# Transformer layer with decaying Hebbian attention state and spiking feed-forward output

A Trainium2 kernel in raw Bass, and a series of changes to it. Each change is traced through the code, then its result is given.

The kernel pipelines eight batches through `iteration`, each call walking 16 slots in which batch g does attention, g-1 the output projection and up projection, g-2 the down projection and spike counts, and g+1 its first norm and projections. Each engine has its own instruction stream: SP issues the stores and most loads, PE the matmuls and transposes into eight PSUM tensors (`p_u`, `p_k`, `p_y`, `p_a`, `p_c`), ACT the copies and activations, DVE the Hebbian products, scans and reciprocals, Pool the query products and residual adds. In `project` and `up` the matmul operands are split into a high and a low part and multiplied in three passes. Only named semaphores order the engines, and most waits count increments per batch, half, tile or slot. The last batch is finished by a separate tail.

## The inputs

The reference program's inputs, by name, type and shape:

~~~text
L0_attn_x: float32 [8, 512, 256]
L0_attn_W_qkv: float32 [768, 256]
L0_attn_W_o: float32 [256, 256]
L0_attn_W_LTM: float32 [16, 16, 16]
L0_attn_V_gs: float32 [16]
L0_attn_V_T0: float32 [16]
L0_attn_beta_tau: float32 [16]
L0_attn_beta_gm: float32 [16]
L0_attn_C_ch: float32 [16]
L0_attn_gamma: float32 [16]
L0_attn_alpha_ppd: float32 [1]
L0_attn_IC_threshold: float32 [1]
L0_ffn_W_fc: float32 [1024, 256]
L0_ffn_W_proj: float32 [256, 1024]
~~~

## The kernel

This version passes the check below. Parts that the changes do not touch are left out, as marked.

~~~python
from contextlib import ExitStack
import numpy as np
import concourse.bass as bass
from concourse import mybir
F32 = mybir.dt.float32
F32R = mybir.dt.float32r
BF16 = mybir.dt.bfloat16
ALU = mybir.AluOpType
ACT = mybir.ActivationFunctionType
AX = mybir.AxisListType
B, L, D, H, DK, F = 8, 512, 256, 16, 16, 1024
P = 128
KT = D // P
HALVES = KT
HH = H // HALVES
TILES = L // P
FT = F // P
GRP = 4
SLOTS = 16
HS = SLOTS // HALVES
NS = 4
NZ = 4
NV = 8
NU = 3
LN_EPS = 1e-5
STEPS, BETA, THRESHOLD = 5, 0.9, 1.0
# ... lines 27 to 42 left out
DRIVES = spike_drives()
BELOW_ONE = float(np.nextafter(np.float32(1), np.float32(0)))
# ... lines 45 to 48 left out
def build(nc, x, w_qkv, w_o, w_fc, w_proj, w_ltm, head_params, shared_params, ident, head_mask, pick, out):
    ctx = ExitStack()
    with ctx:
        def sb(name, shape, dt=F32):
            return ctx.enter_context(nc.sbuf_tensor(name, shape, dt))
        def ps(name, shape):
            return ctx.enter_context(nc.psum_tensor(name, shape, F32))
        def sem(name):
            return ctx.enter_context(nc.semaphore(name))
# ... lines 58 to 107 left out
        v_rows = nc.dram_tensor("v_rows", (2 * HALVES, P, L), F32, kind="Internal").ap()
# ... lines 109 to 122 left out
        wfc_raw = ht[:, :, :].rearrange("p f l -> p (f l)")[:, 0:KT * F].rearrange("p (t n) -> p t n", t=KT)
        wqkv_raw = state[:, :, :, :].rearrange("p z i l -> p (z i l)")[:, 0:KT * 3 * D].rearrange(
            "p (t n) -> p t n", t=KT)
        p_u = [ps(f"p_u{i}", [P, L]) for i in range(NU)]
        p_k = ps("p_k", [P, L])
        p_y = ps("p_y", [P, L])
        p_a = ps("p_a", [P, L])
        p_c = [ps(f"p_c{i}", [P, L]) for i in range(2)]
        S = {name: sem(name) for name in """
            x_in wv_in wkq_in params_in tables_in weights_in again_in out_done
            setup_ready setup_exp wv_high wv_low wk_high wk_low wq_high wq_low wide_high wide_low
            halves_set ones_ready wv_mean wv_centred wkq_mean wkq_centred wide_mean wide_copied wide_centred wo_mean wo_centred tables_done setup_step
            n1_stats n1_sum n1_mean n1_var n1_dev n1_step n1_done  xt_turned xt_done xt_high xt_low
            k_proj k_sq k_var k_dev k_rdev k_spread k_scale k_done k_bank  v_proj v_done  q_proj q_done
            v_out hebb_done state_done prod_done sum_done y_done
            o_proj o_done n2_var n2_dev n2_step n2_done x1_done
            n3_var n3_dev n3_step n3_done  x1_turned x1t_done x1t_high x1t_low
            up_done relu_done h_done down_done yf_done
            sign_done count_done spk_done n4_stats n4_mean n4_var n4_dev n4_step n4_offset n4_done pool_step res_done
# ... lines 142 to 144 left out
        def at(value):
            return max(value, 0) if isinstance(value, int) else value
        def run(iteration):
# ... lines 148 to 152 left out
            iteration(B - 1, True, True, True, False)
        def tokens(u):
            return slice(u * P, (u + 1) * P)
        def heads_inside(a):
# ... lines 157 to 159 left out
        def heads_last(w):
            return w.rearrange("p (c e h) -> p c h e", h=HH, e=DK)
        def by_tile(a, b):
            return a[b * L:(b + 1) * L, :].rearrange("(u p) d -> p u d", p=P)
        LAST = B - 1
        def pair_cols(pair):
            return slice(2 * pair * P, 2 * (pair + 1) * P)
        def part(bank, i):
            return bank[:, i * D:(i + 1) * D]
        turn_bank = [p_a, p_y]
        TAIL_SET = {2: 1, 3: 2, 4: 1}
        up_bank = [p_u[2], p_k, p_u[0], p_u[1]]
        down_bank = [p_a, p_y, p_u[2], p_k]
        PASSES = ((0, 0), (0, 1), (1, 0))
        block = ctx.enter_context(nc.Block())
        @block.sync
        def _(sp):
            w_rows = w_qkv.rearrange("(t p) n -> p t n", p=P)
            sp.dma_start(xa[:, :, :], by_tile(x, 0)).then_inc(S["x_in"], 16)
            sp.dma_start(ident_sb[:, :], ident).then_inc(S["tables_in"], 16)
            sp.dma_start(wqkv_raw[:, :, 2 * D:3 * D], w_rows[:, :, 2 * D:3 * D]).then_inc(S["wv_in"], 16)
            sp.dma_start(wqkv_raw[:, :, 0:2 * D], w_rows[:, :, 0:2 * D]).then_inc(S["wkq_in"], 16)
            sp.dma_start(wfc_raw, w_fc.rearrange("(t p) n -> p t n", p=P)).then_inc(S["weights_in"], 16)
            sp.dma_start(wo_sb[:, :, :], w_o.rearrange("(t p) n -> p t n", p=P)).then_inc(S["weights_in"], 16)
            sp.dma_start(wproj_sb[:, :, :], w_proj.rearrange("(t p) n -> p t n", p=P)).then_inc(S["weights_in"], 16)
            def load_x(b):
                sp.wait_ge(S["xt_turned"], at(KT * b))
                sp.dma_start(xa[:, :, :], by_tile(x, b)).then_inc(S["x_in"], 16)
            def store_v(b, half):
                sp.wait_ge(S["v_done"], at(2 * b + half + 1))
                sp.dma_start(v_rows[(2 * b + half) % 4], vf[:, half, :]).then_inc(S["v_out"], 16)
            def spread_v(b, s):
                half, features = step_features(s)
                if s % HS == 0:
                    sp.wait_ge(S["v_out"], 16 * (2 * b + half + 1))
                for i, d in enumerate(features):
                    n = 2 * (SLOTS * b + s) + i
                    sp.wait_ge(S["hebb_done"], at(n - NV + 1))
                    rows = v_rows[(2 * b + half) % 4, d * HH:(d + 1) * HH, :]
                    sp.dma_start(vrep[:, n % NV, :], rows.unsqueeze(0).broadcast_to([DK, HH, L])).then_inc(
                        v_in[n % NV], 16)
            def store_out(b):
                sp.wait_ge(S["res_done"], at(b + 1))
                sp.dma_start(by_tile(out, b), x1[b % 2][:, :, :]).then_inc(S["out_done"], 16)
            def load_again(b):
                sp.wait_ge(S["out_done"], at(16 * (b - 1)))
                sp.dma_start(x1[b % 2][:, :, :], by_tile(x, b)).then_inc(S["again_in"], 16)
            load_x(1)
            store_v(0, 0)
            for g in range(B):
                for s in range(SLOTS):
                    spread_v(g, s)
                    if s == 4: store_v(g, 1)
                    if s == 2 and g >= 3: store_out(g - 3)
                    if s == 5 and g >= 1: load_again(g - 1)
                    if s == 6 and g == LAST:
                        sp.wait_ge(S["xt_turned"], KT * B)
                        sp.dma_start(xa[:, :, :], by_tile(x, LAST)).then_inc(S["again_in"], 16)
                    if s == 13 and g < B - 1: store_v(g + 1, 0)
                    if s == 12 and g < B - 2: load_x(g + 2)
            store_out(B - 3)
            store_out(B - 2)
            for u in range(TILES):
                if u < TILES - 1:
                    sp.wait_ge(S["tail_sum"], u + 1)
                else:
                    sp.wait_ge(S["tail_res"], 1)
                row = LAST * L + u * P
                sp.dma_start(out[row:row + P, :], xa[:, u, :]).then_inc(S["out_done"], 16)
            sp.wait_ge(S["out_done"], 16 * (LAST + TILES))
        @block.tensor
        def _(pe):
            def turn_x(b, t):
# ... lines 233 to 237 left out
                last.then_inc(S["xt_turned"], 1)
            def project(b, first_col, done, bank=p_a):
                for t in range(KT):
                    for i, j in PASSES:
                        last = pe.matmul(bank[:, :], wqkv_s[:, i, t, first_col:first_col + P], xt[:, j, t, :],
                                         start=(t == i == j == 0), stop=(t == KT - 1 and i == 1))
                last.then_inc(S[done], 1)
            def project_v(b, half):
                pe.wait_ge(S["xt_low"], at(KT * (b + 1)))
                pe.wait_ge(S["k_done"], at(2 * b + half))
                if half == 0: pe.wait_ge(S["x1t_done"], at(KT * (b - 1)))
                project(b, 2 * D + half * P, "v_proj")
            def project_k(b, half):
                pe.wait_ge(S["v_done"], at(2 * b + half + 1))
                project(b, D + half * P, "k_proj")
            def project_q(b, half):
                pe.wait_ge(S["k_dev"], at(2 * b + half + 1))
                project(b, half * P, "q_proj")
            def key_variance(b, half):
                pe.wait_ge(S["k_sq"], at(2 * b + half + 1))
                for u in range(TILES):
                    last = pe.matmul(p_a[:, u * HH:(u + 1) * HH], ksq[:, u * P:(u + 1) * P], mean_sb[:, :],
                                     start=True, stop=True)
                last.then_inc(S["k_var"], 1)
            def key_scale(b, half):
                pe.wait_ge(S["k_spread"], at(2 * b + half + 1))
                if b > 0 or half > 0: pe.wait_ge(S["q_done"], 2 * b + half + 1)
                for u in range(TILES):
                    scale = krx[:, u, :, :].rearrange("p e h -> p (e h)")
                    last = pe.transpose(p_a[:, tokens(u)], scale, ident_sb[:, :])
                last.then_inc(S["k_scale"], 1)
# ... lines 269 to 286 left out
            def project_out(b, t):
                pe.wait_ge(S["relu_done"], at(FT * b - 1 + t))
                pe.wait_ge(S["y_done"], at(2 * (b + 1)))
                for i in range(2):
                    for half in range(HALVES):
                        last = pe.matmul(p_c[(t + 1) % 2][:, i * D:(i + 1) * D], yt[:, half, tokens(2 * t + i)],
                                         wo_sb[:, half, :], start=(half == 0), stop=(half == HALVES - 1))
                last.then_inc(S["o_proj"], 1)
            def down(b, u, next_too):
                if u == 0: pe.wait_ge(S["h_done"], at(FT * (b + 1)))
                if u < 2 and next_too: pe.wait_ge(S["o_done"], at(2 * (b + 1) + u + 1))
                if u >= 2: pe.wait_ge(S["yf_done"], at(TILES * b + u - 1))
                for f in range(FT):
                    last = pe.matmul(p_c[(u + 1) % 2][:, 0:D], ht[:, f, tokens(u)], wproj_sb[:, f, :],
                                     start=(f == 0), stop=(f == FT - 1))
                last.then_inc(S["down_done"], 1)
            def count_spikes(b, pair):
                pe.wait_ge(S["sign_done"], at(2 * b + pair + 1))
                pe.wait_ge(S["yf_done"], at(TILES * b + 3 + pair))
                for j in range(STEPS):
                    last = pe.matmul(p_c[(pair + 1) % 2][:, :], ident_b[:, :], sign[:, pair, j, :, :],
                                     start=(j == 0), stop=(j == STEPS - 1))
                last.then_inc(S["count_done"], 1)
            def turn_x1(b, t):
                pe.wait_ge(S["n3_done"], at(TILES * (b + 1)))
                pe.wait_ge(S["k_done"], min(2 * (b + 2), 2 * B))
                pe.wait_ge(S["xt_done"], min(KT * (b + 3), KT * B))
                pe.wait_ge(S["x1t_done"], at(KT * b + t))
                for u in range(TILES):
                    last = pe.transpose(p_a[:, tokens(u)], oo[:, u, t * P:(t + 1) * P], ident_sb[:, :])
                last.then_inc(S["x1_turned"], 1)
            def up(b, f):
                pe.wait_ge(S["x1t_low"], at(KT * (b + 1)))
                pe.wait_ge(S["relu_done"], at(FT * b + f - 1))
                if b == LAST - 1 and f == 1:
                    pe.wait_ge(S["yf_done"], TILES * b)
                elif f < 2:
                    pe.wait_ge(S["spk_done"], at(2 * (b - 1) + f + 1))
                for t in range(KT):
                    for i, j in PASSES:
                        last = pe.matmul(p_c[(f + 1) % 2][:, :], wfc_s[:, i, t, f * P:(f + 1) * P], x1t[:, j, t, :],
                                         start=(t == i == j == 0), stop=(t == KT - 1 and i == 1))
                last.then_inc(S["up_done"], 1)
            def up_first_pair(b):
                for f in range(2):
                    pe.wait_ge(S["relu_done"], at(FT * b + f - 1))
                    if f == 1:
                        pe.wait_ge(S["yf_done"], TILES * b)
                    else:
                        pe.wait_ge(S["spk_done"], 2 * (b - 1) + 1)
                    for t in range(KT):
                        pe.wait_ge(S["x1t_high"], KT * b + t + 1)
                        for i in range(2):
                            pe.matmul(p_c[(f + 1) % 2][:, :], wfc_s[:, i, t, f * P:(f + 1) * P], x1t[:, 0, t, :],
                                      start=(t == i == 0), stop=False)
                pe.wait_ge(S["x1t_low"], KT * (b + 1))
                for f in range(2):
                    for t in range(KT):
                        last = pe.matmul(p_c[(f + 1) % 2][:, :], wfc_s[:, 0, t, f * P:(f + 1) * P], x1t[:, 1, t, :],
                                         start=False, stop=(t == KT - 1))
                    last.then_inc(S["up_done"], 1)
            def count_last():
                pe.wait_ge(S["sign_done"], 2 * (LAST - 1))
                pe.wait_ge(S["x1t_high"], KT * LAST)
                for j in range(STEPS):
                    last = pe.matmul(p_a[:, :], ident_b[:, :], sign[:, 1, j, :, :], start=(j == 0),
                                     stop=(j == STEPS - 1))
                last.then_inc(S["count_done"], 1)
            def column_means(bank, src, done):
                for t in range(KT):
                    last = pe.matmul(bank, ones_sb[:, :], src[:, t, :], start=(t == 0), stop=(t == KT - 1))
                last.then_inc(S[done], 1)
            pe.wait_ge(S["ones_ready"], 1)
            pe.wait_ge(S["wv_in"], 16)
            column_means(p_u[0][:, 0:D], wqkv_raw[:, :, 2 * D:3 * D], "wv_mean")
            pe.wait_ge(S["wkq_in"], 16)
            column_means(p_u[1][:, 0:2 * D], wqkv_raw[:, :, 0:2 * D], "wkq_mean")
            pe.wait_ge(S["tables_in"], 32)
            turn_x(0, 0)
            turn_x(0, 1)
# ... lines 367 to 375 left out
            def iteration(g, now, before, two_before, after):
                b, b1, b2 = g + 1, g - 1, g - 2
                for s in range(SLOTS):
                    if g == 0 and s == 1:
                        pe.wait_ge(S["weights_in"], 48)
                        pe.wait_ge(S["v_done"], 1)
                        column_means(p_c[0][:, :], wfc_raw[:, :, 0:L], "wide_mean")
# ... lines 383 to 385 left out
                        pe.wait_ge(S["wo_centred"], 1)
                        pe.wait_ge(S["wide_centred"], 2)
                    if g == 1 and s == 9: pe.wait_ge(S["wide_low"], 4)
                    if g == 0 and s == 4: pe.wait_ge(S["tables_done"], 1)
                    if before and s in (0, 1): sums(b1, 6 + s)
                    if now and s >= 4 and s % 2 == 0: sums(g, (s - 4) // 2)
                    if now:
                        if s == 0: project_v(g, 1)
                        if s == 1: project_k(g, 1)
                        if s == 2: key_variance(g, 1)
                    if before and s == 2:
                        project_out(b1, 0)
                        project_out(b1, 1)
                    if now and s == 3: project_q(g, 1)
                    if after and s == 6: turn_x(b, 0)
                    if now and s == 4: key_scale(g, 1)
                    if two_before and 3 <= s < 7: down(b2, s - 3, before)
                    if after:
                        if s == 7: turn_x(b, 1)
# ... lines 405 to 414 left out
                    if before and after:
                        if s == 10: up(b1, 0)
                        if s == 11:
                            up(b1, 1)
                            key_variance(b, 0)
                            up(b1, 2)
                        if s == 13:
                            up(b1, 3)
                            up(b1, 4)
                            key_scale(b, 0)
                        if s == 14: up(b1, 5)
                        if s == 15:
                            up(b1, 6)
                            up(b1, 7)
                    if not after:
                        if s == 10: up_first_pair(b1)
                        if 11 <= s < 14:
                            up(b1, 2 * (s - 10))
                            up(b1, 2 * (s - 10) + 1)
                        if s == 14:
                            count_last()
                            down(b1, 0, False)
            run(iteration)
# ... lines 438 to 480 left out
        def _(act):
            act.dma_start(wt[:, :], heads_inside(w_ltm)).then_inc(S["params_in"], 16)
            act.dma_start(hp[:, :, :].rearrange("p n t -> p (n t)"),
                          heads_inside(head_params.rearrange("p n t -> p (n t)"))).then_inc(S["params_in"], 16)
            act.dma_start(shp[:, :], shared_params).then_inc(S["params_in"], 16)
            act.dma_start(mask_sb[:, :], heads_inside(head_mask)).then_inc(S["tables_in"], 16)
            act.wait_ge(S["setup_ready"], 1)
            nc.scalar.activation(zt[:, :], absv[:, :], ACT.Exp, scale=-1.0).then_inc(S["setup_exp"], 1)
            def deviation(n, b):
                act.wait_ge(S[f"n{n}_var"], at(b + 1))
                eps = eps_sb[:, 0:1] if n < 4 else eps_sb[:, 2:3] if b == LAST - 1 else eps_sb[:, 1:2]
                nc.scalar.activation(dev[n - 1][:, :], squares[n][:, :], ACT.Sqrt, bias=eps, scale=1.0 / D).then_inc(
                    S[f"n{n}_dev"], 1)
            def total_x(b):
                act.wait_ge(S["x_in"], 16 * (b + 1))
                for u in range(TILES):
                    last = nc.scalar.activation(passed[:, u, :], xa[:, u, :], ACT.Identity, accum_out=total[1][:, u:u + 1])
                last.then_inc(S["n1_sum"], 1)
                act.wait_ge(S["n1_sum"], b)
                nc.scalar.activation(minus_mean_x[b % 3][:, :], total[1][:, :], ACT.Identity, scale=-1.0 / D).then_inc(
                    S["n1_mean"], 1)
# ... lines 502 to 507 left out
            def norm(n, b, src, dst, used, count):
                act.wait_ge(S[f"n{n}_step"], at(b + 1))
                act.wait_ge(S[used], at(count))
                for u in range(TILES):
                    nc.scalar.activation(dst[:, u, :], src[:, u, :], ACT.Identity,
                                         scale=rdev[n - 1][:, u:u + 1]).then_inc(S[f"n{n}_done"], 1)
            def norm4(b):
                act.wait_ge(S["n4_offset"], at(b + 1))
                for u in range(TILES):
                    nc.scalar.activation(spk[:, u, :], spk[:, u, :], ACT.Identity, scale=rdev[3][:, u:u + 1],
                                         bias=nmr[:, u:u + 1]).then_inc(S["n4_done"], 1)
            def copy(src, dst, ready, count, done):
                act.wait_ge(S[ready], at(count))
                nc.scalar.copy(dst, src).then_inc(S[done], 1)
            def norm1(b):
                norm(1, b, xa, xa, "x_in", 16 * (b + 1))
            def copy_xt(b, t):
                act.wait_ge(S["xt_low"], at(KT * (b - 1) + t + 1))
                copy(p_a[:, :], xf[:, t, :], "xt_turned", KT * b + t + 1, "xt_done")
                copy(xf[:, t, :], xt[:, 0, t, :], "xt_done", KT * b + t + 1, "xt_high")
            def square_k(b, half):
                act.wait_ge(S["k_proj"], at(2 * b + half + 1))
                act.wait_ge(S["k_done"], at(2 * b + half))
                nc.scalar.copy(kc[:, :], p_a[:, :])
                nc.scalar.activation(ksq[:, :], p_a[:, :], ACT.Square).then_inc(S["k_sq"], 1)
            def key_deviation(b, half):
                act.wait_ge(S["k_var"], at(2 * b + half + 1))
                nc.scalar.activation(kdev[:, :], p_a[:, 0:TILES * HH], ACT.Sqrt, bias=eps_sb[:, 0:1]).then_inc(
                    S["k_dev"], 1)
            def spread_k(b, half):
                act.wait_ge(S["k_rdev"], at(2 * b + half + 1))
                act.wait_ge(S["k_scale"], at(2 * b + half))
                scale = krd[:, :].rearrange("p (u h) -> p u h", h=HH).unsqueeze(2)
                nc.scalar.copy(krx[:, :, :, :], scale.broadcast_to([P, TILES, DK, HH])).then_inc(S["k_spread"], 1)
            def copy_v(b, half):
                act.wait_ge(S["v_out"], at(16 * (2 * (b - 1) + half + 1)))
                copy(p_a[:, :], vf[:, half, :], "v_proj", 2 * b + half + 1, "v_done")
            def copy_key(b):
                act.wait_ge(S["hebb_done"], DK * (2 * b + 1))
                copy(kf[:, :], p_k[:, :], "k_done", 2 * b + 2, "k_bank")
# ... lines 548 to 550 left out
            def copy_y(b, half):
                act.wait_ge(S["o_proj"], at(2 * b))
                copy(p_y[:, :], yt[:, half, :], "sum_done", HS * b + 4 * (half + 1), "y_done")
            def copy_o(b, t):
                act.wait_ge(S["x1_turned"], at(KT * b))
                copy(p_c[(t + 1) % 2][:, :], oo[:, 2 * t:2 * t + 2, :].rearrange("p u d -> p (u d)"), "o_proj",
                     2 * b + t + 1, "o_done")
            def squares_o(b):
# ... lines 559 to 562 left out
                last.then_inc(S["n2_var"], 1)
            def squares_x1(b):
                act.wait_ge(S["n1_mean"], b + 1)
                act.wait_ge(S["x1_done"], b + 1)
                for u in range(TILES):
                    last = nc.scalar.activation(passed[:, u, :], x1[b % 2][:, u, :], ACT.Square,
                                                bias=minus_mean_x[b % 3][:, u:u + 1], accum_out=squares[3][:, u:u + 1])
                last.then_inc(S["n3_var"], 1)
            def copy_x1t(b, t):
                act.wait_ge(S["x1t_low"], at(KT * (b - 1) + t + 1))
                copy(p_a[:, :], x1f[:, t, :], "x1_turned", KT * b + t + 1, "x1t_done")
                copy(x1f[:, t, :], x1t[:, 0, t, :], "x1t_done", KT * b + t + 1, "x1t_high")
            def hidden(b, f):
                act.wait_ge(S["up_done"], at(FT * b + f + 1))
                act.wait_ge(S["h_done"], at(FT * b + f - 1))
                nc.scalar.activation(hr[:, f % 2, :], p_c[(f + 1) % 2][:, :], ACT.Relu).then_inc(S["relu_done"], 1)
                act.wait_ge(S["relu_done"], at(FT * b + f + 1))
                nc.scalar.activation(ht[:, f, :], hr[:, f % 2, :], ACT.Square).then_inc(S["h_done"], 1)
            def copy_count_last():
                act.wait_ge(S["res_done"], LAST - 2)
                copy(p_a[:, :], spk[:, 2:4, :].rearrange("p u d -> p (u d)"), "count_done", 2 * (LAST - 1), "spk_done")
            def copy_yf(b, u):
                act.wait_ge(S["sign_done"], at(2 * (b - 1) + u // 2 + 1))
                copy(p_c[(u + 1) % 2][:, 0:D], yf[:, u, :], "down_done", TILES * b + u + 1, "yf_done")
            def signs(b, pair):
                act.wait_ge(S["yf_done"], at(TILES * b + 2 * (pair + 1)))
                act.wait_ge(S["count_done"], at(2 * (b - 1) + pair + 1))
                for j in range(STEPS):
                    last = nc.scalar.activation(sign[:, pair, j, :, :], yf[:, 2 * pair:2 * pair + 2, :], ACT.Sign,
                                                bias=drive_sb[:, j:j + 1], scale=BELOW_ONE)
                last.then_inc(S["sign_done"], 1)
            def copy_count(b, pair):
                act.wait_ge(S["res_done"], at(b))
                copy(p_c[(pair + 1) % 2][:, :], spk[:, 2 * pair:2 * pair + 2, :].rearrange("p u d -> p (u d)"),
                     "count_done", 2 * b + pair + 1, "spk_done")
            def total_count(b, pair):
                act.wait_ge(S["res_done"], at(b))
                act.wait_ge(S["n4_offset"], at(b))
                act.wait_ge(S["count_done"], 2 * b + pair + 1)
                for i in range(2):
# ... lines 603 to 627 left out
            act.wait_ge(S["wv_centred"], 1)
            nc.scalar.copy(wqkv_s[:, 0, :, 2 * D:3 * D], wqkv_raw[:, :, 2 * D:3 * D]).then_inc(S["wv_high"], 1)
            copy_xt(0, 0)
            copy_xt(0, 1)
# ... lines 632 to 646 left out
            def iteration(g, now, before, two_before, after):
                b, b1, b2 = g + 1, g - 1, g - 2
                for s in range(SLOTS):
                    if g == 0 and s in (3, 4):
                        copy(p_c[s - 3][:, :], hr[:, s - 3, :], "wide_mean", s - 2, "wide_copied")
                    if g == 0 and s == 9:
                        act.wait_ge(S["wide_centred"], 2)
                        nc.scalar.copy(wfc_s[:, 0, :, :], wfc_raw).then_inc(S["wide_high"], 1)
                    if g == 0 and s == 15: centre_out()
                    if s == 0:
                        if after: total_x(b)
                        if now: copy_v(g, 1)
                        if two_before:
                            hidden(b2, 6)
                            hidden(b2, 7)
                    if s == 1:
                        if now: square_k(g, 1)
                    if s == 2:
                        if before: copy_y(b1, 1)
                        if now: key_deviation(g, 1)
                        if after:
                            squares_x(b)
                            deviation(1, b)
                    if s == 3:
                        if before:
                            copy_o(b1, 0)
                            copy_o(b1, 1)
# ... lines 674 to 676 left out
                            deviation(2, b1)
                    if s == 4:
                        if now: spread_k(g, 1)
                        if after: norm1(b)
                        if two_before: copy_yf(b2, 0)
                    if s == 5:
                        if before: norm(2, b1, oo, oo, "x1_done", b1)
                        if two_before:
                            copy_yf(b2, 1)
                            signs(b2, 0)
                    if s == 6:
                        if two_before: copy_yf(b2, 2)
                    if s == 7:
                        if now: copy_key(g)
                        if before:
                            squares_x1(b1)
                            deviation(3, b1)
                        if after: copy_xt(b, 0)
                    if s == 8:
                        if after: copy_xt(b, 1)
                        if two_before: copy_yf(b2, 3)
                        if before: norm(3, b1, x1[b1 % 2], oo, "x1_done", b1 + 1)
                    if s == 9:
                        if two_before and after: total_count(b2, 0)
                        if two_before and not after: copy_count(b2, 0)
                        if before:
                            copy_x1t(b1, 0)
                            copy_x1t(b1, 1)
# ... lines 705 to 741 left out
            run(iteration)
            def tail_deviation(n, first, count, number):
                act.wait_ge(S[f"tail_var{n}"], number)
                tiles = slice(first, first + count)
# ... lines 746 to 782 left out
        def _(dve):
# ... lines 784 to 801 left out
            def scales(n, b):
                dve.wait_ge(S[f"n{n}_dev"], at(b + 1))
                dve.wait_ge(S[f"n{n}_done"], at(TILES * b))
                v.reciprocal(rdev[n - 1][:, :], dev[n - 1][:, :]).then_inc(S[f"n{n}_step"], 1)
            def mean_out():
                dve.wait_ge(S["weights_in"], 48)
                step(v.tensor_reduce(osum[:, :], wo_sb[:, :, :], AX.X, ALU.add))
                v.tensor_scalar(osum[:, :], osum[:, :], -1.0 / D, None, ALU.mult).then_inc(S["wo_mean"], 1)
            def key_reciprocal(b, half):
                dve.wait_ge(S["k_dev"], at(2 * b + half + 1))
                dve.wait_ge(S["k_spread"], at(2 * b + half))
                v.reciprocal(krd[:, :], kdev[:, :]).then_inc(S["k_rdev"], 1)
            def norm_k(b, half):
                dve.wait_ge(S["k_scale"], at(2 * b + half + 1))
                if half == 0:
                    dve.wait_ge(S["hebb_done"], 2 * DK * b)
                else:
                    dve.wait_ge(S["k_bank"], at(b))
                normed = p_k if half == 0 else kf
                v.tensor_tensor(normed[:, :], p_a[:, :], kc[:, :], ALU.mult).then_inc(S["k_done"], 1)
            def hebbian(b, s, i):
                n = 2 * (SLOTS * b + s) + i
                dve.wait_ge(v_in[n % NV], 16 * (n // NV + 1))
                dve.wait_ge(S["state_done"], at(n - NU + 1))
                if s == 0 and i == 0: dve.wait_ge(S["k_done"], 2 * b + 1)
                if s == HS and i == 0: dve.wait_ge(S["k_bank"], b + 1)
                v.tensor_tensor(p_u[n % NU][:, :], vrep[:, n % NV, :], p_k[:, :], ALU.mult).then_inc(
                    S["hebb_done"], 1)
            def scan(b, s, i):
                half, features = step_features(s)
                r = half * DK + features[i]
                n = 2 * (SLOTS * b + s) + i
                dve.wait_ge(S["hebb_done"], n + 1)
                if i == 0:
                    dve.wait_ge(S["prod_done"], at(SLOTS * b + s + 1 - NS))
                v.tensor_tensor_scan(state[:, s % NS, i, :], ret[:, r:r + 1].broadcast_to([P, L]),
                                     p_u[n % NU][:, :], 0.0, ALU.mult, ALU.add).then_inc(S["state_done"], 1)
# ... lines 839 to 916 left out
            def tables():
                for half in range(HALVES):
                    hs = slice(half * DK, (half + 1) * DK)
                    step(v.scalar_tensor_tensor(t0[:, hs], sp_v[:, hs], hp[:, 3, half:half + 1], t1[:, hs], ALU.mult,
                                                ALU.mult))
                for half in range(HALVES):
                    hs = slice(half * DK, (half + 1) * DK)
                    step(v.scalar_tensor_tensor(coef[:, hs], signm[:, hs], hp[:, 5, half:half + 1], t0[:, hs], ALU.mult,
                                                ALU.mult))
                mask = mask_sb[:, :].unsqueeze(1)
                for half in range(HALVES):
                    hs = slice(half * DK, (half + 1) * DK)
                    v.tensor_tensor(wblk[:, half, :, :], mask.broadcast_to([P, DK, HH]),
                                    wt[:, hs].unsqueeze(2).broadcast_to([P, DK, HH]), ALU.mult)
                    for dl in range(4):
                        by_group = coef[:, hs].rearrange("p (g l) -> p g l", g=GRP)[:, :, dl]
                        last = v.tensor_tensor(summer[:, half, dl, :, dl * HH:(dl + 1) * HH],
                                               mask.broadcast_to([P, GRP, HH]),
                                               by_group.unsqueeze(2).broadcast_to([P, GRP, HH]), ALU.mult)
                last.then_inc(S["tables_done"], 1)
            def iteration(g, now, before, two_before, after):
                b, b1, b2 = g + 1, g - 1, g - 2
                for s in range(SLOTS):
                    first = s % HS == 0
                    if now and not first: hebbian(g, s, 0)
                    if s > 0 and now: scan(g, s - 1, 1)
                    if s == 0 and before: scan(b1, SLOTS - 1, 1)
                    if before and s == 8: scales(3, b1)
                    if now:
                        if first: hebbian(g, s, 0)
                        hebbian(g, s, 1)
                        scan(g, s, 0)
                    if g == 0 and s == 1: tables()
                    if after and s == 3: scales(1, b)
                    if now and s == 4: key_reciprocal(g, 1)
                    if before and s == 5: scales(2, b1)
                    if now and s == 6: norm_k(g, 1)
                    if two_before and after and s == 13: scales(4, b2)
                    if g == 0 and s == 13: mean_out()
                    if after and s == 13: key_reciprocal(b, 0)
                    if after and s == 15: norm_k(b, 0)
            run(iteration)
            tail_steps = [0]
            def tail_step(ins):
                tail_steps[0] += 1
                ins.then_inc(S["tail_step"], 1)
                dve.wait_ge(S["tail_step"], tail_steps[0])
            def tail_moments(n, first, count, srcs):
                k = TAIL_SET[n]
                for u, src in zip(range(first, first + count), srcs):
# ... lines 967 to 970 left out
                last.then_inc(S[f"tail_var{n}"], 1)
            def tail_reciprocal(n, first, count, number):
                dve.wait_ge(S[f"tail_dev{n}"], number)
                tiles = slice(first, first + count)
                k = TAIL_SET[n]
                tail_step(v.reciprocal(rdev[k][:, tiles], dev[k][:, tiles]))
            def tail_attention_moments(pair):
                dve.wait_ge(S["tail_out"], pair + 1)
                dve.wait_ge(S["n2_var"], LAST)
                tail_moments(2, 2 * pair, 2, [part(p_u[pair], i) for i in range(2)])
            def tail_attention(pair):
                dve.wait_ge(S["n2_done"], TILES * LAST)
                tail_reciprocal(2, 2 * pair, 2, pair + 1)
                dve.wait_ge(S["again_in"], 16 * B)
                for i in range(2):
                    u = 2 * pair + i
                    last = v.scalar_tensor_tensor(xa[:, u, :], part(p_u[pair], i), rdev[1][:, u:u + 1],
                                                  xa[:, u, :], ALU.mult, ALU.add)
                last.then_inc(S["tail_x1"], 1)
                dve.wait_ge(S["tail_x1"], pair + 1)
                dve.wait_ge(S["n3_var"], LAST)
                tail_moments(3, 2 * pair, 2, [xa[:, 2 * pair + i, :] for i in range(2)])
            def tail_norm3(pair):
                dve.wait_ge(S["n3_done"], TILES * LAST)
                tail_reciprocal(3, 2 * pair, 2, pair + 1)
                dve.wait_ge(S["x1_turned"], KT * LAST)
                for u in (2 * pair, 2 * pair + 1):
                    last = v.tensor_scalar(oo[:, u, :], xa[:, u, :], rdev[2][:, u:u + 1], None, ALU.mult)
# ... lines 999 to 1017 left out
            def count_rest(pair, j):
                tiles = slice(2 * pair, 2 * pair + 2)
                if j == 0:
                    dve.wait_ge(S["yf_done"], TILES * (LAST - 1) + 2 * (pair + 1))
                    dve.wait_ge(S["res_done"], LAST - 1)
                    tail_step(v.tensor_scalar(spk[:, tiles, :], yf[:, tiles, :], DRIVES[0], None, ALU.is_gt))
# ... lines 1024 to 1036 left out
            def tail_spikes(u):
# ... lines 1038 to 1043 left out
                else:
                    tail_step(v.tensor_scalar(yf[:, u, :], yf[:, u, :], mean, scale, ALU.subtract, ALU.mult))
                    v.tensor_tensor(xa[:, u, :], xa[:, u, :], yf[:, u, :], ALU.add).then_inc(S["tail_res"], 1)
            scan(LAST, SLOTS - 1, 1)
            last_read()
# ... lines 1049 to 1071 left out
        def _(pool):
            p = nc.gpsimd
            def read(b, s):
                pool.wait_ge(S["state_done"], at(2 * (SLOTS * b + s + 1)))
                pool.wait_ge(S["sum_done"], at(HS * b + s // 2 - 1))
                if s % HS == 0:
                    pool.wait_ge(S["q_done"], at(2 * b + s // HS + 1))
                p.tensor_tensor(prod[:, s % NZ, :, :], state[:, s % NS, :, :],
                                qf[:, s // HS, :].unsqueeze(1).broadcast_to([P, 2, L]), ALU.mult).then_inc(
                    S["prod_done"], 1)
            def add_attention(b):
                pool.wait_ge(S["n2_done"], at(TILES * (b + 1)))
                pool.wait_ge(S["again_in"], at(16 * (b + 1)))
                p.tensor_tensor(x1[b % 2][:, :, :], x1[b % 2][:, :, :], oo[:, :, :], ALU.add).then_inc(S["x1_done"], 1)
            def add_feed_forward(b):
                pool.wait_ge(S["n4_done"], at(TILES * (b + 1)))
                p.tensor_tensor(x1[b % 2][:, :, :], x1[b % 2][:, :, :], spk[:, :, :], ALU.add).then_inc(S["res_done"], 1)
            def rest(value, high, low, ready, count, done):
                pool.wait_ge(S[ready], at(count))
                p.tensor_tensor(low, value, high.bitcast(F32), ALU.subtract).then_inc(S[done], 1)
            def low_x(b, t):
                rest(xf[:, t, :], xt[:, 0, t, :], xt[:, 1, t, :], "xt_high", KT * b + t + 1, "xt_low")
            def low_x1(b, t):
                rest(x1f[:, t, :], x1t[:, 0, t, :], x1t[:, 1, t, :], "x1t_high", KT * b + t + 1, "x1t_low")
# ... lines 1096 to 1125 left out
            def centre_wide(part):
                cols = slice(part * L, (part + 1) * L)
                pool.wait_ge(S["wide_copied"], part + 1)
                p.tensor_tensor(wfc_raw[:, :, cols], wfc_raw[:, :, cols],
                                hr[:, part, :].unsqueeze(1).broadcast_to([P, KT, L]), ALU.subtract).then_inc(
                    S["wide_centred"], 1)
            def low_wide(t, part):
                cols = slice(part * L, (part + 1) * L)
                rest(wfc_raw[:, t, cols], wfc_s[:, 0, t, cols], wfc_s[:, 1, t, cols], "wide_high", 1, "wide_low")
            def iteration(g, now, before, two_before, after):
                b, b1, b2 = g + 1, g - 1, g - 2
                for s in range(SLOTS):
                    if two_before and after and s == 14: spike_offsets(b2)
                    if not after and s == 9:
                        low_x1(b1, 0)
                        low_x1(b1, 1)
                    if s > 0 and now: read(g, s - 1)
                    if g == 0 and s in (5, 6): centre_wide(s - 5)
                    if g == 0 and 10 <= s < 14: low_wide((s - 10) // 2, s % 2)
                    if s == 0 and before: read(b1, SLOTS - 1)
                    if before and s == 6: add_attention(b1)
                    if after and s in (7, 9): low_x(b, (s - 7) // 2)
                    if before and after and s == 10:
                        low_x1(b1, 0)
                        low_x1(b1, 1)
                    if two_before and after and s == 15: add_feed_forward(b2)
            run(iteration)
            for b in (LAST - 2, LAST - 1):
                moments_of(4, b)
                spike_offsets(b)
                add_feed_forward(b)
            for u in range(TILES - 1):
                pool.wait_ge(S["tail_norm4"], u + 1)
                p.tensor_tensor(xa[:, u, :], xa[:, u, :], yf[:, u, :], ALU.add).then_inc(S["tail_sum"], 1)
def constants():
    ident = np.eye(P, dtype=np.float32)
# ... lines 1162 to 1167 left out
def kernel(**inputs):
# ... lines 1169 to 1190 left out
    for name, value in given.items():
        value = np.ascontiguousarray(value)
        arrays[f"in_{name}"] = value
        args.append(nc.dram_tensor(f"in_{name}", value.shape, _mybir.dt.from_np(value.dtype),
                                   kind="ExternalInput").ap())
    out = nc.dram_tensor("out", (B * L, D), _mybir.dt.float32, kind="ExternalOutput").ap()
# ... lines 1197 to 1200 left out
~~~

## The check

Each version is built for the chip and then run in the instruction-level simulator with its race detector on. The run must end, and the outputs must be finite and agree with the reference within bounds. A version can fail by a data race (a PSUM bank conflict among them), a semaphore race, a deadlock, NaN or inf, wrong values, a read of memory that it has not written, or a refusal by the build. The simulator fills memory that was never written with NaN and refuses most reads of bytes that still belong to an earlier tile.

## Change 1, to the kernel above

This one passes the check and is taken as given; a later change starts from it.

~~~diff
--- before.py
+++ after.py
@@ -584,13 +584,13 @@
             def copy_yf(b, u):
                 act.wait_ge(S["sign_done"], at(2 * (b - 1) + u // 2 + 1))
                 copy(p_c[(u + 1) % 2][:, 0:D], yf[:, u, :], "down_done", TILES * b + u + 1, "yf_done")
-            def signs(b, pair):
+            def signs(b, pair, first=0, count=STEPS):
                 act.wait_ge(S["yf_done"], at(TILES * b + 2 * (pair + 1)))
                 act.wait_ge(S["count_done"], at(2 * (b - 1) + pair + 1))
-                for j in range(STEPS):
+                for j in range(first, first + count):
                     last = nc.scalar.activation(sign[:, pair, j, :, :], yf[:, 2 * pair:2 * pair + 2, :], ACT.Sign,
                                                 bias=drive_sb[:, j:j + 1], scale=BELOW_ONE)
-                last.then_inc(S["sign_done"], 1)
+                if first + count == STEPS: last.then_inc(S["sign_done"], 1)
             def copy_count(b, pair):
                 act.wait_ge(S["res_done"], at(b))
                 copy(p_c[(pair + 1) % 2][:, :], spk[:, 2 * pair:2 * pair + 2, :].rearrange("p u d -> p (u d)"),
~~~

## Change 2, to the kernel above

~~~diff
--- before.py
+++ after.py
@@ -245,7 +245,7 @@
             def project_v(b, half):
                 pe.wait_ge(S["xt_low"], at(KT * (b + 1)))
                 pe.wait_ge(S["k_done"], at(2 * b + half))
-                if half == 0: pe.wait_ge(S["x1t_done"], at(KT * (b - 1)))
+                if half == 0: pe.wait_ge(S["x1t_done"], at(KT * (b - 1) - 1))
                 project(b, 2 * D + half * P, "v_proj")
             def project_k(b, half):
                 pe.wait_ge(S["v_done"], at(2 * b + half + 1))
@@ -303,6 +303,7 @@
             def count_spikes(b, pair):
                 pe.wait_ge(S["sign_done"], at(2 * b + pair + 1))
                 pe.wait_ge(S["yf_done"], at(TILES * b + 3 + pair))
+                if pair == 1: pe.wait_ge(S["x1t_done"], KT * (b + 2))
                 for j in range(STEPS):
                     last = pe.matmul(p_c[(pair + 1) % 2][:, :], ident_b[:, :], sign[:, pair, j, :, :],
                                      start=(j == 0), stop=(j == STEPS - 1))
@@ -311,9 +312,11 @@
                 pe.wait_ge(S["n3_done"], at(TILES * (b + 1)))
                 pe.wait_ge(S["k_done"], min(2 * (b + 2), 2 * B))
                 pe.wait_ge(S["xt_done"], min(KT * (b + 3), KT * B))
-                pe.wait_ge(S["x1t_done"], at(KT * b + t))
+                pe.wait_ge(S["x1t_done"], at(KT * (b - 1) + t + 1))
+                if t == 1: pe.wait_ge(S["yf_done"], at(TILES * b))
+                bank = p_a if t == 0 else p_c[0]
                 for u in range(TILES):
-                    last = pe.transpose(p_a[:, tokens(u)], oo[:, u, t * P:(t + 1) * P], ident_sb[:, :])
+                    last = pe.transpose(bank[:, tokens(u)], oo[:, u, t * P:(t + 1) * P], ident_sb[:, :])
                 last.then_inc(S["x1_turned"], 1)
             def up(b, f):
                 pe.wait_ge(S["x1t_low"], at(KT * (b + 1)))
@@ -392,6 +395,7 @@
                     if now:
                         if s == 0: project_v(g, 1)
                         if s == 1: project_k(g, 1)
+                        if s == 1 and two_before: up(b2, 7)
                         if s == 2: key_variance(g, 1)
                     if before and s == 2:
                         project_out(b1, 0)
@@ -423,9 +427,7 @@
                             up(b1, 4)
                             key_scale(b, 0)
                         if s == 14: up(b1, 5)
-                        if s == 15:
-                            up(b1, 6)
-                            up(b1, 7)
+                        if s == 15: up(b1, 6)
                     if not after:
                         if s == 10: up_first_pair(b1)
                         if 11 <= s < 14:
@@ -570,7 +572,7 @@
                 last.then_inc(S["n3_var"], 1)
             def copy_x1t(b, t):
                 act.wait_ge(S["x1t_low"], at(KT * (b - 1) + t + 1))
-                copy(p_a[:, :], x1f[:, t, :], "x1_turned", KT * b + t + 1, "x1t_done")
+                copy((p_a if t == 0 else p_c[0])[:, :], x1f[:, t, :], "x1_turned", KT * b + t + 1, "x1t_done")
                 copy(x1f[:, t, :], x1t[:, 0, t, :], "x1t_done", KT * b + t + 1, "x1t_high")
             def hidden(b, f):
                 act.wait_ge(S["up_done"], at(FT * b + f + 1))
@@ -656,11 +658,10 @@
                     if s == 0:
                         if after: total_x(b)
                         if now: copy_v(g, 1)
-                        if two_before:
-                            hidden(b2, 6)
-                            hidden(b2, 7)
+                        if two_before: hidden(b2, 6)
                     if s == 1:
                         if now: square_k(g, 1)
+                        if two_before: hidden(b2, 7)
                     if s == 2:
                         if before: copy_y(b1, 1)
                         if now: key_deviation(g, 1)
~~~

The change turns the second half of x1 through `p_c[0]` instead of `p_a`, adjusts the waits around it, and moves `up(b2, 7)` and `hidden(b2, 7)` into slot 1 of the next iteration. Two things are to be checked: whether `p_c[0]` has no pending reader or writer between `turn_x1` and `copy_x1t`, and whether each `up` and `hidden` still pairs in order without a circular wait.

`turn_x1(b1, 1)` writes `p_c[0]` after `down(b2, 3)`, whose result `copy_yf(b2, 3)` reads. The added `yf_done` wait at `TILES * b` covers that read and parks nothing: `n3_done`, awaited above it, comes from `norm(3, ...)`, which follows that copy in ACT slot 8, and the Trainium skill's PSUM page makes ScalarE a strict FIFO. Next, `count_spikes(b2, 1)` waits for `x1t_done` at `KT * (b + 2)`, both halves of b1. This closes no circle: `signs(b2, 1)` needs `copy_yf(b2, 3)`, and no `signs` is printed between it and `copy_x1t(b1, 1)`. `up(b1, 1)` waits for `x1t_low`. `project_v` counts the one half left in `p_a`.

Seven `up` calls stand in slots 10 to 15 and `up(b2, 7)` in the next slot 1, so `up_done` gains 8 per batch. That call needs `relu_done` at 8*b2+6, from `hidden(b2, 5)`. In ACT slot 1 `square_k` needs `project_k(g, 1)`, issued before `up(b2, 7)`, and `k_done` at 2*g+1, which `project_v(g, 1)` has awaited already; `hidden(b2, 7)` follows. `project_out(b1, 1)` awaits `relu_done` at `FT * b1` before reusing `p_c[0]`.

Verdict: it passes the check.

Result: the version passed the check.

## Change 3, on top of change 1

~~~diff
--- before.py
+++ after.py
@@ -129,7 +129,7 @@
         p_a = ps("p_a", [P, L])
         p_c = [ps(f"p_c{i}", [P, L]) for i in range(2)]
         S = {name: sem(name) for name in """
-            x_in wv_in wkq_in params_in tables_in weights_in again_in out_done
+            x_in wv_in wkq_in params_in tables_in weights_in again_in last_in out_done
             setup_ready setup_exp wv_high wv_low wk_high wk_low wq_high wq_low wide_high wide_low
             halves_set ones_ready wv_mean wv_centred wkq_mean wkq_centred wide_mean wide_copied wide_centred wo_mean wo_centred tables_done setup_step
             n1_stats n1_sum n1_mean n1_var n1_dev n1_step n1_done  xt_turned xt_done xt_high xt_low
@@ -214,7 +214,7 @@
                     if s == 5 and g >= 1: load_again(g - 1)
                     if s == 6 and g == LAST:
                         sp.wait_ge(S["xt_turned"], KT * B)
-                        sp.dma_start(xa[:, :, :], by_tile(x, LAST)).then_inc(S["again_in"], 16)
+                        sp.dma_start(xa[:, :, :], by_tile(x, LAST)).then_inc(S["last_in"], 16)
                     if s == 13 and g < B - 1: store_v(g + 1, 0)
                     if s == 12 and g < B - 2: load_x(g + 2)
             store_out(B - 3)
@@ -683,15 +683,16 @@
                         if before: norm(2, b1, oo, oo, "x1_done", b1)
                         if two_before:
                             copy_yf(b2, 1)
-                            signs(b2, 0)
+                            signs(b2, 0, 0, 1)
                     if s == 6:
+                        if before:
+                            squares_x1(b1)
+                            deviation(3, b1)
                         if two_before: copy_yf(b2, 2)
                     if s == 7:
                         if now: copy_key(g)
-                        if before:
-                            squares_x1(b1)
-                            deviation(3, b1)
                         if after: copy_xt(b, 0)
+                        if two_before: signs(b2, 0, 1, 4)
                     if s == 8:
                         if after: copy_xt(b, 1)
                         if two_before: copy_yf(b2, 3)
@@ -941,16 +942,16 @@
                     if now and not first: hebbian(g, s, 0)
                     if s > 0 and now: scan(g, s - 1, 1)
                     if s == 0 and before: scan(b1, SLOTS - 1, 1)
-                    if before and s == 8: scales(3, b1)
                     if now:
                         if first: hebbian(g, s, 0)
                         hebbian(g, s, 1)
                         scan(g, s, 0)
                     if g == 0 and s == 1: tables()
-                    if after and s == 3: scales(1, b)
                     if now and s == 4: key_reciprocal(g, 1)
+                    if after and s == 4: scales(1, b)
                     if before and s == 5: scales(2, b1)
                     if now and s == 6: norm_k(g, 1)
+                    if before and s == 8: scales(3, b1)
                     if two_before and after and s == 13: scales(4, b2)
                     if g == 0 and s == 13: mean_out()
                     if after and s == 13: key_reciprocal(b, 0)
@@ -981,7 +982,7 @@
             def tail_attention(pair):
                 dve.wait_ge(S["n2_done"], TILES * LAST)
                 tail_reciprocal(2, 2 * pair, 2, pair + 1)
-                dve.wait_ge(S["again_in"], 16 * B)
+                dve.wait_ge(S["last_in"], 16)
                 for i in range(2):
                     u = 2 * pair + i
                     last = v.scalar_tensor_tensor(xa[:, u, :], part(p_u[pair], i), rdev[1][:, u:u + 1],
@@ -1143,7 +1144,7 @@
                     if g == 0 and s in (5, 6): centre_wide(s - 5)
                     if g == 0 and 10 <= s < 14: low_wide((s - 10) // 2, s % 2)
                     if s == 0 and before: read(b1, SLOTS - 1)
-                    if before and s == 6: add_attention(b1)
+                    if before and s == 5: add_attention(b1)
                     if after and s in (7, 9): low_x(b, (s - 7) // 2)
                     if before and after and s == 10:
                         low_x1(b1, 0)
~~~

The change gives the last `xa` load its own semaphore `last_in`, splits `signs(b2, 0)` over two slots, and moves `squares_x1`, `deviation(3, b1)`, `scales` and `add_attention` to other places. Two things are to be checked: whether the new orders on the engines leave no circular wait through `n2_done`, `x1_done` and `n3_step`, and whether `again_in` and `last_in` reach exactly the counts awaited.

Pool slot 5 issues `read(g, 4)`, then `add_attention(b1)`, which waits for `n2_done` from `norm(2, ...)` in ACT slot 5; that needs `scales(2, b1)` in DVE slot 5. DVE gets there with `prod_done` at 16*g+2 for `scan(g, 5, 0)`, and Pool has given 16*g+5. `scales(1, b)` in DVE slot 4 now follows `key_reciprocal(g, 1)`, as `norm1(b)` follows `spread_k(g, 1)` in ACT slot 4. `squares_x1(b1)` in ACT slot 6 awaits `x1_done` from that `add_attention`, whose input from ACT, `norm(2, ...)`, stands ahead of it in slot 5. `copy_key(g)` follows in slot 7 and frees `hebbian(g, 8, 0)`; `scan(g, 8, 0)` asks `prod_done` 16*g+5, already reached by `read(g, 4)`. `scales(3, b1)` then raises `n3_step` for `norm(3, ...)` in ACT slot 8, and its wait for `n3_done` at `TILES * b1` protects the earlier reads of `rdev[2]`. Of the two `signs` calls only the second raises `sign_done`, since 1 + 4 is `STEPS`.

`load_again` runs for batches 0 to 6, giving `again_in` 7 * 16 = 112, which is what `add_attention(6)` asks. The one load under `g == LAST` gives `last_in` 16, the count in `tail_attention`.

Verdict: it passes the check.

Result: the version passed the check.

## Change 4, on top of change 2

~~~diff
--- before.py
+++ after.py
@@ -427,7 +427,9 @@
                             up(b1, 4)
                             key_scale(b, 0)
                         if s == 14: up(b1, 5)
-                        if s == 15: up(b1, 6)
+                        if s == 15:
+                            up(b1, 6)
+                            up(b1, 7)
                     if not after:
                         if s == 10: up_first_pair(b1)
                         if 11 <= s < 14:
~~~

The change issues `up(b1, 7)` in slot 15 again, with the call `up(b2, 7)` in slot 1 of the next iteration left in place. Two things are to be checked: whether `up_done` rises exactly `FT` times per batch, as the counts in `hidden` assume, and whether every write of `p_c[0]` by `up` is ordered against the `hidden` that reads that bank.

In one iteration PE issues `up(b1, 0)` to `up(b1, 7)` in slots 10 to 15, and slot 1 of the next iteration still issues `up(b2, 7)` for the same batch. Each call ends in `last.then_inc(S["up_done"], 1)`, so a batch gives 9 increments, while `hidden` waits for `FT * b + f + 1`, which assumes 8. For batch 0 the count is already 8 after slot 15 of g = 1.

Both `up(0, 7)` calls write `p_c[0]`. At g = 2, ACT slot 1 runs `square_k(2, 1)`, which waits for `project_k(2, 1)`, and then `hidden(0, 7)`, whose `up_done` wait of 8 was met by the first call. PE issues the second `up(0, 7)` right after `project_k(2, 1)`; it waits for `x1t_low` 2 and `relu_done` 6, which `hidden(0, 5)` supplies. So PE may write `p_c[0]` while `hidden(0, 7)` reads it, a bank access that the Trainium skill's PSUM page says is not arbitrated. The surplus count first misleads batch 1, whose `up(1, 0)` stands later, in slot 10.

Verdict: it fails with a data race.

Result: the version failed with a data race.

~~~text
PsumBankConflict: PSUM bank conflict (core 0): Activation READ(p_c0) and the earlier PE WRITE(p_c0) both use PSUM bank 6, partitions 0-31, and nothing orders them: the earlier instruction is PE instruction #312 and engine Activation is only synchronized with PE instructions through #306. Two engines may not access one 2048-byte PSUM bank within the same 32-partition quadrant at the same time, reads included and whether or not their bytes overlap (here partitions 0-127 on PE and 0-127 on Activation): the bank is one single-ported RAM per partition and the hardware does not arbitrate. On trn2 the NEFF runs to completion and NRT reports TRAINIUM_NC_ERROR_TYPE_PSUM_COLLISION (NRT_EXEC_COMPLETED_WITH_ERR, code 1004), a colliding read can return corrupted data and a colliding Activation or DVE write is mostly dropped; measured for every pairing of a PE write, an Activation read or write and a DVE read or write in one block, clean across quadrants and across banks. Order the two with a semaphore wait, or put them on different banks. (neuron-cc's scheduler fences such pairs, in a pass concourse does not run; Tile serializes the accesses to each PSUM bank.)
[cut]
~~~

## Change 5, on top of change 2

~~~diff
--- before.py
+++ after.py
@@ -129,7 +129,7 @@
         p_a = ps("p_a", [P, L])
         p_c = [ps(f"p_c{i}", [P, L]) for i in range(2)]
         S = {name: sem(name) for name in """
-            x_in wv_in wkq_in params_in tables_in weights_in again_in out_done
+            x_in wv_in wkq_in params_in tables_in weights_in again_in last_in out_done
             setup_ready setup_exp wv_high wv_low wk_high wk_low wq_high wq_low wide_high wide_low
             halves_set ones_ready wv_mean wv_centred wkq_mean wkq_centred wide_mean wide_copied wide_centred wo_mean wo_centred tables_done setup_step
             n1_stats n1_sum n1_mean n1_var n1_dev n1_step n1_done  xt_turned xt_done xt_high xt_low
@@ -214,7 +214,7 @@
                     if s == 5 and g >= 1: load_again(g - 1)
                     if s == 6 and g == LAST:
                         sp.wait_ge(S["xt_turned"], KT * B)
-                        sp.dma_start(xa[:, :, :], by_tile(x, LAST)).then_inc(S["again_in"], 16)
+                        sp.dma_start(xa[:, :, :], by_tile(x, LAST)).then_inc(S["last_in"], 16)
                     if s == 13 and g < B - 1: store_v(g + 1, 0)
                     if s == 12 and g < B - 2: load_x(g + 2)
             store_out(B - 3)
@@ -586,13 +586,13 @@
             def copy_yf(b, u):
                 act.wait_ge(S["sign_done"], at(2 * (b - 1) + u // 2 + 1))
                 copy(p_c[(u + 1) % 2][:, 0:D], yf[:, u, :], "down_done", TILES * b + u + 1, "yf_done")
-            def signs(b, pair):
+            def signs(b, pair, first=0, count=STEPS):
                 act.wait_ge(S["yf_done"], at(TILES * b + 2 * (pair + 1)))
                 act.wait_ge(S["count_done"], at(2 * (b - 1) + pair + 1))
-                for j in range(STEPS):
+                for j in range(first, first + count):
                     last = nc.scalar.activation(sign[:, pair, j, :, :], yf[:, 2 * pair:2 * pair + 2, :], ACT.Sign,
                                                 bias=drive_sb[:, j:j + 1], scale=BELOW_ONE)
-                last.then_inc(S["sign_done"], 1)
+                if first + count == STEPS: last.then_inc(S["sign_done"], 1)
             def copy_count(b, pair):
                 act.wait_ge(S["res_done"], at(b))
                 copy(p_c[(pair + 1) % 2][:, :], spk[:, 2 * pair:2 * pair + 2, :].rearrange("p u d -> p (u d)"),
@@ -942,16 +942,16 @@
                     if now and not first: hebbian(g, s, 0)
                     if s > 0 and now: scan(g, s - 1, 1)
                     if s == 0 and before: scan(b1, SLOTS - 1, 1)
-                    if before and s == 8: scales(3, b1)
                     if now:
                         if first: hebbian(g, s, 0)
                         hebbian(g, s, 1)
                         scan(g, s, 0)
                     if g == 0 and s == 1: tables()
-                    if after and s == 3: scales(1, b)
                     if now and s == 4: key_reciprocal(g, 1)
+                    if after and s == 4: scales(1, b)
                     if before and s == 5: scales(2, b1)
                     if now and s == 6: norm_k(g, 1)
+                    if before and s == 8: scales(3, b1)
                     if two_before and after and s == 13: scales(4, b2)
                     if g == 0 and s == 13: mean_out()
                     if after and s == 13: key_reciprocal(b, 0)
@@ -982,7 +982,7 @@
             def tail_attention(pair):
                 dve.wait_ge(S["n2_done"], TILES * LAST)
                 tail_reciprocal(2, 2 * pair, 2, pair + 1)
-                dve.wait_ge(S["again_in"], 16 * B)
+                dve.wait_ge(S["last_in"], 16)
                 for i in range(2):
                     u = 2 * pair + i
                     last = v.scalar_tensor_tensor(xa[:, u, :], part(p_u[pair], i), rdev[1][:, u:u + 1],
@@ -1144,7 +1144,7 @@
                     if g == 0 and s in (5, 6): centre_wide(s - 5)
                     if g == 0 and 10 <= s < 14: low_wide((s - 10) // 2, s % 2)
                     if s == 0 and before: read(b1, SLOTS - 1)
-                    if before and s == 6: add_attention(b1)
+                    if before and s == 5: add_attention(b1)
                     if after and s in (7, 9): low_x(b, (s - 7) // 2)
                     if before and after and s == 10:
                         low_x1(b1, 0)
~~~

The change gives the last `xa` load its own semaphore `last_in`, lets `signs` take a range of steps, and moves `scales(1, b)`, `scales(3, b1)` and `add_attention(b1)` within the schedule. Two things are to be checked: whether the moved calls leave no circular wait among `n2_done`, `prod_done`, `k_bank` and `n3_step`, and whether `again_in` and `last_in` reach exactly the counts awaited.

Pool slot 5 issues `read(g, 4)` and then `add_attention(b1)`, which awaits `n2_done` from `norm(2, ...)` in ACT slot 5, hence `scales(2, b1)` at the end of DVE slot 5. DVE reaches it with `prod_done` 16*g+2 for `scan(g, 5, 0)`; Pool has given 16*g+5. `scales(1, b)` in slot 4 needs `deviation(1, b)` from ACT slot 2, and the `key_reciprocal(g, 1)` now ahead of it feeds `spread_k(g, 1)`, which precedes `norm1(b)` on ACT. In DVE slot 8 `scales(3, b1)` stands behind `hebbian(g, 8, 0)`, which awaits `k_bank`. `copy_key(g)` opens ACT slot 7, ahead of `norm(3, ...)` in slot 8, which awaits `n3_step`. `scan(g, 8, 0)` asks `prod_done` 16*g+5, given by `read(g, 4)`. Every wait points to earlier work.

`load_again` runs for batches 0 to 6, so `again_in` ends at 7 * 16 = 112, the count of `add_attention(6)`. The single load under `g == LAST` brings `last_in` to 16, as `tail_attention` asks. `signs(b2, 0)` by default still covers five steps with one increment.

Verdict: it passes the check.

Result: the version passed the check.

## Change 6, on top of change 5

~~~diff
--- before.py
+++ after.py
@@ -129,7 +129,7 @@
         p_a = ps("p_a", [P, L])
         p_c = [ps(f"p_c{i}", [P, L]) for i in range(2)]
         S = {name: sem(name) for name in """
-            x_in wv_in wkq_in params_in tables_in weights_in again_in last_in out_done
+            x_in wv_in wkq_in params_in tables_in weights_in again_in out_done
             setup_ready setup_exp wv_high wv_low wk_high wk_low wq_high wq_low wide_high wide_low
             halves_set ones_ready wv_mean wv_centred wkq_mean wkq_centred wide_mean wide_copied wide_centred wo_mean wo_centred tables_done setup_step
             n1_stats n1_sum n1_mean n1_var n1_dev n1_step n1_done  xt_turned xt_done xt_high xt_low
@@ -214,7 +214,7 @@
                     if s == 5 and g >= 1: load_again(g - 1)
                     if s == 6 and g == LAST:
                         sp.wait_ge(S["xt_turned"], KT * B)
-                        sp.dma_start(xa[:, :, :], by_tile(x, LAST)).then_inc(S["last_in"], 16)
+                        sp.dma_start(xa[:, :, :], by_tile(x, LAST)).then_inc(S["again_in"], 16)
                     if s == 13 and g < B - 1: store_v(g + 1, 0)
                     if s == 12 and g < B - 2: load_x(g + 2)
             store_out(B - 3)
@@ -684,15 +684,16 @@
                         if before: norm(2, b1, oo, oo, "x1_done", b1)
                         if two_before:
                             copy_yf(b2, 1)
-                            signs(b2, 0)
+                            signs(b2, 0, 0, 1)
                     if s == 6:
+                        if before:
+                            squares_x1(b1)
+                            deviation(3, b1)
                         if two_before: copy_yf(b2, 2)
                     if s == 7:
                         if now: copy_key(g)
-                        if before:
-                            squares_x1(b1)
-                            deviation(3, b1)
                         if after: copy_xt(b, 0)
+                        if two_before: signs(b2, 0, 1, 4)
                     if s == 8:
                         if after: copy_xt(b, 1)
                         if two_before: copy_yf(b2, 3)
@@ -982,7 +983,7 @@
             def tail_attention(pair):
                 dve.wait_ge(S["n2_done"], TILES * LAST)
                 tail_reciprocal(2, 2 * pair, 2, pair + 1)
-                dve.wait_ge(S["last_in"], 16)
+                dve.wait_ge(S["again_in"], 16 * B)
                 for i in range(2):
                     u = 2 * pair + i
                     last = v.scalar_tensor_tensor(xa[:, u, :], part(p_u[pair], i), rdev[1][:, u:u + 1],
~~~

The change returns the last `xa` load from `last_in` to `again_in`, splits `signs(b2, 0)` over slots 5 and 7, and moves `squares_x1` and `deviation(3, b1)` to slot 6. Two things are to be checked: whether `add_attention` reaching its `again_in` count proves that its own `x1` load has landed, and whether the new scalar engine order leaves no circular wait through `x1_done` and `sign_done`.

`load_again(6)`, in SP slot 5 of g = 7, brings `again_in` to 7 * 16 = 112. In slot 6 SP issues the `xa` load on the same semaphore, to 128, after waits for `xt_turned` 16 and `hebb_done` up to 230, work of DVE slot 2; nothing makes it wait for the first load or for `add_attention(6)`. `add_attention(6)` in Pool slot 5 waits for 112. Its `n2_done` wait and the `read(7, 4)` before it rest on DVE work through slot 5, fed by `spread_v(7, 5)`, which SP issued before `load_again(6)`. The Trainium skill's DMA page says each participating engine posts its own +1 and that the later of two transfers in flight on one semaphore can fill the earlier one's count. From 96, part of the 16 may come from the `xa` load, so the wait can pass while `x1[0]` is still incomplete.

The new ACT order adds no fault here. `squares_x1(b1)` in slot 6 needs `add_attention`, which needs `n2_done` from ACT slot 5, ahead of it. `sign_done` still rises once, in slot 7, since 1 + 4 is `STEPS`. The ambiguous `again_in` wait decides.

Verdict: it fails with a semaphore race.

Result: the version failed with a semaphore race.

~~~text
SemaphoreRace: Pool (I-6828) waits for semaphore $106 again_in >= 112, which can be met by SP (I-615) (incremented it to 112) and also by SP (I-621) (incremented it to 128): on hardware the wait may pass after either.
~~~
